# A change to a kernel

A Trainium2 kernel in raw Bass. Each change is traced through the code before it is run; then its result is given, and at the end why.

## The inputs

From the reference program:

~~~python
kernel_name = 'mk_gnn_preln_d4_gnn_r8_c592e9'
~~~

The reference program's inputs, by name, type and shape:

~~~text
x: float32 [2500, 256]
src: int32 [80000]
dst: int32 [80000]
edge_attr_256: float32 [80000, 256]
edge_type_8: int32 [80000]
L0_gnn_W_l: float32 [256, 256]
L0_gnn_W_r: float32 [256, 256]
L0_gnn_b_r: float32 [256]
L1_gnn_W1: float32 [256, 512]
L1_gnn_b1: float32 [512]
L1_gnn_bn_gamma: float32 [512]
L1_gnn_bn_beta: float32 [512]
L1_gnn_W2: float32 [512, 256]
L1_gnn_b2: float32 [256]
L1_gnn_ln_w: float32 [256]
L1_gnn_ln_b: float32 [256]
L1_gnn_gn_w: float32 [256]
L1_gnn_gn_b: float32 [256]
L1_gnn_gn_ms: float32 [256]
L2_gnn_weight: float32 [8, 256, 256]
L2_gnn_bias: float32 [256]
L3_gnn_W: float32 [256, 256]
L3_gnn_a_src: float32 [8, 32]
L3_gnn_a_dst: float32 [8, 32]
L3_gnn_gamma: float32 [256]
L3_gnn_beta: float32 [256]
~~~

## The kernel

This version passes the check below. Parts that the changes do not touch are left out, as marked.

~~~python
from contextlib import ExitStack
import concourse.bass as bass
from concourse import mybir
F32 = mybir.dt.float32
I32 = mybir.dt.int32
F16 = mybir.dt.float16
ALU = mybir.AluOpType
ACT = mybir.ActivationFunctionType
AX = mybir.AxisListType
def gnn_kernel(nc, a, out):
    N, D = a["x"].shape
    E = a["src"].shape[0]
    NW, WN = 20, 125
    GT, TE = 5, 128
    GE = GT * TE
    NG = E // GE
    RING = 5
    assert NW * WN == N and NG * GE == E and NG % RING == 0 and NG <= 128
    R = a["L2_gnn_weight"].shape[0]
    H, HD = a["L3_gnn_a_src"].shape
    DH = D + H
    D1 = a["L1_gnn_W1"].shape[1]
    KD, KH = D // 128, D1 // 128
    NC, CN = 5, N // 5
    EPS = 1e-5
    BIG = 1e30
    SLOPE = 0.2
    WEIGHT_LOADS = 20
    MM_STEPS = {0: 1, 2: R // 2, 3: 1}
    with ExitStack() as ctx:
        def sb(name, shape, dt=F32):
            return ctx.enter_context(nc.sbuf_tensor(name, shape, dt))
        def sem(name):
            return ctx.enter_context(nc.semaphore(name))
        h_table = [nc.dram_tensor(f"h_table{l}", (N, D), F32, kind="Internal").ap() for l in range(2)]
        xt_table = nc.dram_tensor("xt_table", (R * N, D), F32, kind="Internal").ap()
        start_table = nc.dram_tensor("start_table", (NG, GE), F32, kind="Internal").ap()
        hh_table = nc.dram_tensor("hh_table", (N, DH), F32, kind="Internal").ap()
        x = sb("x", [WN, NW, D])
        h = sb("h", [WN, NW, D])
        acc = sb("acc", [WN, NW, DH])
        stats = sb("stats", [WN, NW, 6])
        mean_var = sb("mean_var", [WN, NW, 2])
        rstd = sb("rstd", [WN, NW])
        shift = sb("shift", [WN, NW])
        stage = sb("stage", [128, RING * GT * (DH + D)])
        rows = stage[:, 0:RING * GT * DH].rearrange("p (r j c) -> p r j c", r=RING, j=GT)
        attr = stage[:, RING * GT * DH:].rearrange("p (r j c) -> p r j c", r=RING, j=GT)
        src_idx = sb("src_idx", [128, NG + RING, GT], I32)
        rel_idx = sb("rel_idx", [128, NG + RING, GT], I32)
        dst_f = sb("dst_f", [128, NG, GT])
        slot = sb("slot", [128, RING, GT], I32)
        spans = sb("spans", [1, 2, NG], I32)
        src_f = sb("src_f", [128, NG, GT])
        node_iota = sb("node_iota", [128, N])
        ident = sb("ident", [128, 128])
        ones = sb("ones", [128, 128])
        hT = sb("hT", [128, KD, N])
        scratch = hT[:].rearrange("p k n -> p (k n)")
        onehot_t = scratch[0:WN, 0:GE]
        penalty = scratch[0:WN, GE:2 * GE]
        msg = scratch[:, 2 * GE:2 * GE + GT * DH].rearrange("p (j c) -> p j c", j=GT)
        run = scratch[0:H, 2 * GE + GT * DH:3 * GE + GT * DH]
        tail = stage[:, RING * GT * DH:]
        diag = tail[:, 0:H * TE].rearrange("p (h e) -> p h e", h=H)
        masked = tail[0:WN, H * TE:2 * H * TE].rearrange("p (h e) -> p h e", h=H)
        starts = tail[0:H, 2 * H * TE:2 * H * TE + RING * GE].rearrange("p (r e) -> p r e", r=RING)
        last_f = sb("last_f", [128, NG, GT])
        last_max = sb("last_max", [128, GT, H + 1])
        seen = sb("seen", [WN, 1])
        tile_max = sb("tile_max", [WN, GT, H])
        node_ref = sb("node_ref", [WN, 2 * H])
        score = sb("score", [128, GT, H])
        s_dst = sb("s_dst", [WN, NW, H])
        run_max = sb("run_max", [WN, NW, H])
        decay = sb("decay", [WN, H])
        weight = sb("weight", [128, GT, H])
        z1T = stage[:, 0:KH * N].rearrange("p (k n) -> p k n", k=KH)
        nodes_b = sb("nodes_b", [WN, 2, 2 * D])
        nodesT_b = sb("nodesT_b", [128, 2, 4 * WN])
        onehot = [sb("onehot", [128, GT, WN])[:],
                  nodesT_b[:].rearrange("p b n -> p (b n)")[:, 0:GT * WN].rearrange("p (j n) -> p j n", j=GT)]
        xt_out = hT[0:WN, :, 0:R * D]
        hh_out = sb("hh_out", [WN, 2, DH])
        prod = sb("prod", [WN, 2, D])
        w0 = sb("w0", [128, 2 * KD, D])
        w1 = sb("w1", [128, KD, D1])
        w2 = sb("w2", [128, KH, D])
        w_rel = stage[:, RING * GT * (DH + D) - KD * R * D:].rearrange("p (k r d) -> p k r d", k=KD, r=R)
        w_att = sb("w_att", [128, KD, D])
        bias0 = sb("bias0", [WN, D])
        bias_rel = sb("bias_rel", [WN, D])
        gamma = sb("gamma", [WN, D])
        beta = sb("beta", [WN, D])
        a_src = sb("a_src", [WN, D])
        a_dst = sb("a_dst", [WN, D])
        v1 = sb("v1", [128, 3, KH])
        v2 = sb("v2", [128, 6, KD])
        st1 = sb("st1", [128, KH, NC, 6])
        mv1 = sb("mv1", [128, KH, 2])
        sc1 = sb("sc1", [128, 2, KH])
        st2 = sb("st2", [128, KD, NC, 6])
        mv2 = sb("mv2", [128, KD, 2])
        t2 = sb("t2", [128, 8, KD])
        g1 = sb("g1", [128, 4])
        psum = ctx.enter_context(nc.psum_tensor("psum", [128, 8 * 512], F32))
        bank = [psum[:, 512 * i:512 * i + 512] for i in range(8)]
        raw = stage[0:NG, 0:3 * GE].bitcast(I32).rearrange("p (a e) -> p a e", a=3)
        flt = stage[0:NG, 3 * GE:7 * GE].rearrange("p (a e) -> p a e", a=4)
        starts_g = stage[0:NG, 7 * GE:8 * GE]
        span_f = sb("span_f", [NG, 6])
        bounds = sb("bounds", [128, NW + RING + 1])
        cmp = sb("cmp", [NG, 2, NW - 1])
        rank = sb("rank", [NG, 7])
        src_g, rel_g, pos_g, win_g, above, inside, order = (scratch[0:NG, GE * k:GE * k + GE] for k in range(7))
        spare = stage[0:NG, 0:GE]
        iotas = scratch[:, 7 * GE:7 * GE + (NG * GT + 1 + TE) // 2].bitcast(F16)
        tile_iota, lane_iota = iotas[:, 0:NG * GT], iotas[:, NG * GT + 1:NG * GT + 1 + TE]
        zeros = sb("zeros", [128, 320])
        place_of_group = sb("place_of_group", [NG, 2])
        before = sb("before", [128, 128])
        reach = sb("reach", [NG, NW + 1])
        share = sb("share", [NG, NW])
        total = sb("total", [128, NW])
        offset = sb("offset", [128, NW])
        base = sb("base", [NG, NW + RING])
        moves = sb("moves", [128, 4, NG, GT])
        turn_t = scratch[:, 0:GT * 320].bitcast(F16).rearrange("p (j t) -> p j t", j=GT)
        turn_p = scratch[:, GT * 320:GT * 320 + GT * TE].bitcast(F16).rearrange("p (j k e) -> p j k e", j=GT, k=2)
        s_edges, s_x, s_w, s_const = sem("edges_loaded"), sem("x_loaded"), sem("weights_loaded"), sem("constants_ready")
        s_flt, s_lists_t, s_lists = sem("lists_float"), sem("lists_transposed"), sem("lists_ready")
        s_var = [sem(f"var_ready{l}") for l in range(5)]
        s_std = [sem(f"std_ready{l}") for l in range(5)]
        s_rstd = [sem(f"rstd_ready{l}") for l in range(5)]
        s_h = [sem(f"h_ready{l}") for l in range(4)]
        s_table = [sem(f"table_written{l}") for l in range(2)]
        s_x_new = {l: sem(f"x_new{l}") for l in (2, 3)}
        s_xt = [sem(f"xt_written{b}") for b in range(2)]
        s_hh = [sem(f"hh_written{b}") for b in range(2)]
        s_zero = [sem(f"acc_zero{l}") for l in range(4)]
        s_slot = [sem(f"slot_ready{l}") for l in range(4)]
        s_rows = [[sem(f"rows_gathered{l}_{b}") for b in range(RING)] for l in range(4)]
        s_attr = [sem(f"attr_loaded{b}") for b in range(RING)]
        s_onehot = [sem(f"onehot_ready{l}") for l in range(4)]
        s_sum = [sem(f"group_summed{l}") for l in range(4)]
        s_add, s_relu = sem("rows_added"), sem("rows_relu")
        s_nb, s_nt, s_ntc, s_mm, s_ev = ([sem(f"{n}{l}") for l in range(4)] for n in
                                         ("nodes_staged", "nodes_transposed", "nodesT_ready", "product_ready", "product_taken"))
        s_oht, s_ohtc, s_diag, s_spread, s_ref, s_back, s_arg, s_exp, s_msg, s_dec, s_dexp = (
            sem(n) for n in ("onehot_turned", "onehot_t_ready", "diag_ready", "scores_spread", "node_ref_ready",
                             "refs_at_edges", "exponent_ready", "exp_ready", "msg_ready", "decay_ready", "decay_exp"))
        s_z1p, s_z1, s_st1, s_sd1, s_bn, s_z1n = (sem(n) for n in ("z1_product", "z1_ready", "z1_stats", "z1_std", "bn_ready", "z1_normed"))
        s_z2p, s_z2, s_g = sem("z2_product"), sem("z2_ready"), sem("graph_sums_wanted")
        s_gp, s_sd, s_fin, s_ob, s_obt = sem("graph_sums"), sem("std_wanted"), sem("affine_ready"), sem("out_staged"), sem("out_transposed")
        s_sdr = sem("std_done")
        s_wrel = sem("w_rel_loaded")
        s_pen, s_pent, s_starts = sem("starts_ready"), sem("start_table_written"), [sem(f"starts_loaded{b}") for b in range(RING)]
        s_share, s_prefix, s_digits, s_digits_t, s_moves = (sem(n) for n in ("shares_ready", "shares_summed", "digits_ready", "digits_turned", "moves_ready"))
        s_turn, s_turned, s_perm, s_posi = sem("turns_ready"), sem("edges_turned"), sem("permuted_out"), sem("positions_ready")
# ... lines 160 to 163 left out
        def row_bc(v, n):
            return v.rearrange("(a d) -> a d", a=1).broadcast_to([n, v.shape[0]])
        def pairs(eng, step):
            for b in range(2):
                step(0, b, True)
            with eng.Fori(1, NW // 2) as i:
                for b in range(2):
                    step(i, b, False)
        def rings(eng, step):
            with eng.Fori(0, NG // RING) as i:
                for b in range(RING):
                    step(i, b)
        def each_window(eng, g, first_visit, further_visit, by=0):
            word = eng.value_load(spans[0:1, by, bass.ds(g, 1)], min_val=0, max_val=1024 + 32 * NW + NW - 1)
            why = "the list holds windows of nodes"
            first = nc.s_assert_within(eng.snap(word & 31), 0, NW - 1, skip_runtime_bounds_check_because=why)
            end = nc.s_assert_within(eng.snap((word >> 5) & 31), 1, NW, skip_runtime_bounds_check_because=why)
            mixed = eng.snap(word >> 10) if by == 0 else None
            first_visit(first, mixed)
            with eng.If(eng.snap(end - first) > 1):
                second = nc.s_assert_within(eng.snap(first + 1), 1, NW - 1, skip_runtime_bounds_check_because=why)
                with eng.Fori(second, end) as w:
                    further_visit(w, mixed)
        def ring_before(b):
            return (b - 1) % RING
        class Visits:
            def __init__(self, eng, steps=1):
                self.most = steps * NG * NW + 1
                self.eng, self.reg = eng, eng.alloc_register(f"visits_{nc.next_id()}")
                eng.reg_mov(self.reg, 0)
            def next(self):
                self.eng.reg_add(self.reg, self.reg, 1)
                return self.now()
            def now(self):
                return self.eng.snap(self.reg, min_val=1, max_val=self.most)
        def window(t, w):
            return t[:, bass.ds(w, 1), :].rearrange("p w d -> p (w d)")
        block = ctx.enter_context(nc.Block())
        @block.sync
        def _(sp):
# ... lines 204 to 228 left out
            sp.dma_start(h_table[1].rearrange("(w p) d -> p w d", p=WN), h[:]).then_inc(s_table[1], 16)
            attr_h = a["edge_attr_256"].rearrange("(g j p) d -> g p j d", j=GT, p=TE)
            for b in range(RING):
                sp.dma_start(attr[:, b, :, :], attr_h[b, :, :, :]).then_inc(s_attr[b], 16)
            with sp.Fori(0, NG // RING - 1) as i:
                for b in range(RING):
                    sp.wait_ge(s_add, RING * i + b + 1)
                    sp.dma_start(attr[:, b, :, :],
                                 attr_h[bass.ds(RING * i + RING + b, 1), :, :, :].rearrange("g p j d -> (g p) j d")
                                 ).then_inc(s_attr[b], 16)
            sp.wait_ge(s_z2p, KD * NC)
            for k in range(KD):
                sp.dma_start(w_rel[:, k, :, :], a["L2_gnn_weight"][:, 128 * k:128 * k + 128, :].rearrange("r p d -> p r d")
                             ).then_inc(s_wrel, 16)
            xt_h = xt_table.rearrange("(r w p) d -> w p r d", r=R, p=WN)
            def store_xt(i, b, first):
                sp.wait_ge(s_ev[2], R // 2 * (2 * i + b + 1))
                sp.dma_start(xt_h[bass.ds(2 * i + b, 1), :, :, :].rearrange("w p r d -> (w p) r d"),
                             xt_out[:, b, :].rearrange("p (r d) -> p r d", r=R)).then_inc(s_xt[b], 16)
            pairs(sp, store_xt)
            hh_h = hh_table.rearrange("(w p) d -> w p d", p=WN)
            def store_hh(i, b, first):
                sp.wait_ge(s_ev[3], 2 * i + b + 1)
                sp.dma_start(hh_h[bass.ds(2 * i + b, 1), :, :].rearrange("w p d -> (w p) d"),
                             hh_out[:, b, :]).then_inc(s_hh[b], 16)
            pairs(sp, store_hh)
            def load_starts(g, b):
                sp.dma_start(starts[:, b, :], start_table[bass.ds(g, 1), :].broadcast_to([H, GE])).then_inc(s_starts[b], 16)
            sp.wait_ge(s_x_new[2], 1)
            for b in range(RING):
                load_starts(b, b)
            with sp.Fori(0, NG // RING - 1) as i:
                for b in range(RING):
                    sp.wait_ge(s_slot[3], RING * i + b + RING + 1)
                    load_starts(RING * i + b + RING, b)
            sp.wait_ge(s_x_new[3], 1)
            sp.dma_start(out.rearrange("(w p) d -> p w d", p=WN), x[:]).then_inc(s_out, 16)
            sp.wait_ge(s_out, 16)
        @block.gpsimd
        def _(pool):
            nc.gpsimd.memset(ident[:], 0.0)
            nc.gpsimd.memset(ones[:], 1.0)
            nc.gpsimd.memset(src_idx[:, NG:, :], 0)
            nc.gpsimd.memset(rel_idx[:, NG:, :], 0)
            nc.gpsimd.memset(zeros[:], 0.0)
            nc.gpsimd.iota(place_of_group[:], [[GE - 1, 2]], base=0, channel_multiplier=GE, allow_small_or_imprecise_dtypes=True)
            nc.gpsimd.memset(before[:], 1.0)
            nc.gpsimd.memset(base[:], 0.0)
            nc.gpsimd.iota(tile_iota, [[1, NG * GT]], base=0, channel_multiplier=0, allow_small_or_imprecise_dtypes=True)
            nc.gpsimd.iota(lane_iota, [[1, TE]], base=0, channel_multiplier=0, allow_small_or_imprecise_dtypes=True)
            nc.gpsimd.iota(bounds[:], [[WN, NW + RING + 1]], base=0, channel_multiplier=0, allow_small_or_imprecise_dtypes=True)
            nc.gpsimd.iota(node_iota[:], [[1, N]], base=0, channel_multiplier=0, allow_small_or_imprecise_dtypes=True)
            pool.drain()
            nc.gpsimd.affine_select(out=before[:], in_=before[:], compare_op=ALU.is_gt, fill=0.0, base=0,
                                    pattern=[[1, 128]], channel_multiplier=-1)
            nc.gpsimd.affine_select(out=ident[:], in_=ident[:], compare_op=ALU.not_equal, fill=1.0, base=0,
                                    pattern=[[-1, 128]], channel_multiplier=1).then_inc(s_const, 1)
            nc.gpsimd.memset(acc[:], 0.0).then_inc(s_zero[0], 1)
            pool.wait_ge(s_lists, 1)
            pool.wait_ge(s_pent, 16)
            nc.gpsimd.memset(rows[:, :, :, D:D + 1], 1.0).then_inc(s_zero[0], 1)
            def gathers(l, table, width, written):
                for s, n in written:
                    pool.wait_ge(s, n)
                def step(i, b):
                    pool.wait_ge(s_slot[l], RING * i + b + 1)
                    pool.sem_inc(s_begun, 1)
                    for j in range(GT):
                        pool.indirect_dma_start(rows[:, b, j, 0:width], None, table,
                                                bass.IndirectOffsetOnAxis(ap=slot[:, b, j:j + 1], axis=0)
                                                ).then_inc(s_rows[l][b], 16)
                rings(pool, step)
            gathers(0, h_table[0], D, [(s_table[0], 16)])
            pool.wait_ge(s_nb[0], NW)
            nc.gpsimd.memset(acc[:], 0.0).then_inc(s_zero[1], 1)
            gathers(1, h_table[1], D, [(s_table[1], 16)])
            pool.wait_ge(s_perm, 1)
            nc.gpsimd.iota(moves[:, 2, :, :].rearrange("p g j -> p (g j)"), [[TE, NG * GT]], base=0, channel_multiplier=1,
                           allow_small_or_imprecise_dtypes=True).then_inc(s_posi, 1)
            pool.wait_ge(s_nb[1], NW)
            nc.gpsimd.memset(acc[:], 0.0).then_inc(s_zero[2], 1)
            gathers(2, xt_table, D, [(s_xt[b], 16 * NW // 2) for b in range(2)])
            pool.wait_ge(s_x_new[2], 1)
            nc.gpsimd.memset(acc[:], 0.0).then_inc(s_zero[3], 1)
            gathers(3, hh_table, DH, [(s_hh[b], 16 * NW // 2) for b in range(2)])
        @block.scalar
        def _(act):
            def normed(l):
                act.wait_ge(s_var[l], 1)
                nc.scalar.activation(rstd[:], rstd[:], ACT.Sqrt).then_inc(s_std[l], 1)
                act.wait_ge(s_rstd[l], 1)
                with act.Fori(0, NW) as w:
                    nc.scalar.activation(window(h, w), window(x, w), ACT.Relu,
                                         bias=shift[:, bass.ds(w, 1)], scale=rstd[:, bass.ds(w, 1)]).then_inc(s_h[l], 1)
            def turned(l, blocks):
                def step(i, b, first):
                    act.wait_ge(s_nt[l], 2 * i + b + 1)
                    if not first:
                        act.wait_ge(s_mm[l], MM_STEPS[l] * (2 * i + b - 1))
                    nc.scalar.activation(nodesT_b[:, b, 0:blocks * WN], bank[b][:, 0:blocks * WN], ACT.Copy
                                         ).then_inc(s_ntc[l], 1)
                pairs(act, step)
            normed(0)
            turned(0, 2 * KD)
            normed(1)
            def relu_rows(i, b):
                act.wait_ge(s_add, RING * i + b + 1)
                nc.scalar.activation(rows[:, b, :, 0:D], rows[:, b, :, 0:D], ACT.Relu).then_inc(s_relu, 1)
            rings(act, relu_rows)
            def keep_hT(i, b, first):
                act.wait_ge(s_nt[1], 2 * i + b + 1)
                nc.scalar.activation(hT[:, :, bass.ds(WN * (2 * i + b), WN)],
                                     bank[b][:, 0:KD * WN].rearrange("p (k n) -> p k n", k=KD), ACT.Copy
                                     ).then_inc(s_ntc[1], 1)
# ... lines 343 to 364 left out
            def final_relu(i, b, first):
                if not first:
                    act.wait_ge(s_obt, 2 * i + b - 1)
                for k in range(KD):
                    last = nc.scalar.activation(nodesT_b[:, b, WN * k:WN * k + WN], hT[:, k, bass.ds(WN * (2 * i + b), WN)],
                                                ACT.Relu, bias=t2[:, 7, k:k + 1], scale=t2[:, 6, k:k + 1])
                last.then_inc(s_ob, 1)
# ... lines 372 to 376 left out
            def attention(w, mixed):
                v = visits.next()
                act.wait_ge(s_oht, v)
                nc.scalar.activation(onehot_t[:, 0:4 * TE], bank[0][0:WN, :], ACT.Copy)
                nc.scalar.activation(onehot_t[:, 4 * TE:], bank[1][0:WN, 0:TE], ACT.Copy).then_inc(s_ohtc, 1)
                act.wait_ge(s_dec, v)
                nc.scalar.activation(decay[:], decay[:], ACT.Exp).then_inc(s_dexp, 1)
                act.wait_ge(s_arg, v)
                nc.scalar.activation(weight[:], score[:], ACT.Exp).then_inc(s_exp, 1)
# ... lines 386 to 392 left out
        def _(pe):
            pe.wait_ge(s_const, 1)
            pe.wait_ge(s_flt, 1)
            for i, part in enumerate((flt[:, 0, :], flt[:, 1, :], flt[:, 3, :])):
# ... lines 397 to 403 left out
            pe.wait_ge(s_share, 1)
            nc.tensor.matmul(bank[5][0:NG, 0:NW], before[0:NG, 0:NG], share[:], start=True, stop=True)
            nc.tensor.matmul(bank[5][:, NW:2 * NW], ones[0:NG, :], share[:], start=True, stop=True).then_inc(s_prefix, 1)
            def turn(l, blocks):
                def step(i, b, first):
                    pe.wait_ge(s_nb[l], 2 * i + b + 1)
                    if not first:
                        pe.wait_ge(s_ntc[l], 2 * i + b - 1)
                    for k in range(blocks):
                        last = nc.tensor.transpose(bank[b][:, WN * k:WN * k + WN], nodes_b[:, b, 128 * k:128 * k + 128],
                                                   ident[0:WN, 0:WN])
                    last.then_inc(s_nt[l], 1)
                return step
            def two_steps(first_step, second_step):
                for b in range(2):
                    first_step(0, b, True)
                for b in range(2):
                    second_step(0, b, True)
                with pe.Fori(1, NW // 2) as i:
                    for b in range(2):
                        first_step(i, b, False)
                    for b in range(2):
                        second_step(i, b, False)
            def sums(l, width, ready, after=lambda i, b: None):
                visits = Visits(pe)
                nc.tensor.matmul(bank[6][0:WN, 0:width], ident[:, 0:WN], zeros[:, 0:width], start=True, stop=True).then_inc(s_sum[l], 1)
                def step(i, b):
                    def visit(w, mixed):
                        pe.wait_ge(s_onehot[l], visits.next())
                        for j in range(GT):
                            last = nc.tensor.matmul(bank[6 + b % 2][0:WN, 0:width], onehot[b % 2][:, j, :], rows[:, b, j, 0:width],
                                                    start=(j == 0), stop=(j == GT - 1))
                        last.then_inc(s_sum[l], 1)
                    ready(i, b)
                    each_window(pe, RING * i + b, visit, visit, by=int(l == 2))
                    after(i, b)
# ... lines 440 to 451 left out
            def products0(i, b, first):
                pe.wait_ge(s_ntc[0], 2 * i + b + 1)
                if not first:
                    pe.wait_ge(s_ev[0], 2 * i + b - 1)
                for k in range(2 * KD):
                    last = nc.tensor.matmul(bank[2 + b][0:WN, 0:D], nodesT_b[:, b, WN * k:WN * k + WN], w0[:, k, :],
                                            start=(k == 0), stop=(k == 2 * KD - 1))
                last.then_inc(s_mm[0], 1)
            two_steps(turn(0, 2 * KD), products0)
            HALF = (NG * GT + 1) // 2
            def permute(j_stat, j_mov, start, stop):
                for k in range(2):
                    for part in range(2):
                        n = min(HALF, NG * GT - HALF * part)
                        last = nc.tensor.matmul(bank[2 * k + part][:, 0:n], j_stat(k), j_mov(HALF * part, n), start=start, stop=stop)
                return last
            pe.wait_ge(s_ntc[0], NW)
            pe.wait_ge(s_ev[0], NW)
            permute(lambda k: ident[:], lambda o, n: zeros[:, 0:n], True, False).then_inc(s_turned, 1)
            def permute_group(i, b):
                pe.wait_ge(s_turn, RING * i + b + 1)
                for j in range(GT):
                    last = permute(lambda k: turn_p[:, j, k, :], lambda o, n: turn_t[:, j, o:o + n], False, False)
                last.then_inc(s_turned, 1)
            sums(1, D, lambda i, b: pe.wait_ge(s_relu, RING * i + b + 1), permute_group)
            permute(lambda k: ident[:], lambda o, n: zeros[:, 0:n], False, True).then_inc(s_turned, 1)
            pe.wait_ge(s_perm, 1)
            pairs(pe, turn(1, KD))
            pe.wait_ge(s_ntc[1], NW)
            def z1_chunk(c, first):
                for m in range(KH):
                    if not first:
                        pe.wait_ge(s_z1, KH * (c - 1) + m + 1)
                    for k in range(KD):
                        last = nc.tensor.matmul(bank[2 + m][:, 0:CN], w1[:, k, 128 * m:128 * m + 128],
                                                hT[:, k, bass.ds(CN * c, CN)], start=(k == 0), stop=(k == KD - 1))
                    last.then_inc(s_z1p, 1)
            z1_chunk(0, True)
            with pe.Fori(1, NC) as c:
                z1_chunk(c, False)
            pe.wait_ge(s_z1n, KH)
            def z2_chunk(c, first):
                for m in range(KD):
                    if not first:
                        pe.wait_ge(s_z2, KD * (c - 1) + m + 1)
                    for k in range(KH):
                        last = nc.tensor.matmul(bank[m][:, 0:CN], w2[:, k, 128 * m:128 * m + 128],
                                                z1T[:, k, bass.ds(CN * c, CN)], start=(k == 0), stop=(k == KH - 1))
                    last.then_inc(s_z2p, 1)
            z2_chunk(0, True)
            with pe.Fori(1, NC) as c:
                z2_chunk(c, False)
            for n in range(2):
                pe.wait_ge(s_g, n + 1)
                nc.tensor.matmul(bank[4][:, 0:1], ones[:], g1[:, n:n + 1], start=True, stop=True).then_inc(s_gp, 1)
            def out_back(i, b, first):
                pe.wait_ge(s_ob, 2 * i + b + 1)
                if not first:
                    pe.wait_ge(s_ev[1], 2 * i + b - 1)
                for k in range(KD):
                    last = nc.tensor.transpose(bank[2 + b][0:WN, 128 * k:128 * k + 128],
                                               nodesT_b[:, b, WN * k:WN * k + WN], ident[:])
                last.then_inc(s_obt, 1)
            pairs(pe, out_back)
            def products2(i, b, first):
                pe.wait_ge(s_ntc[2], 2 * i + b + 1)
                for q in range(R // 2):
                    if not (first and b == 0):
                        pe.wait_ge(s_ev[2], R // 2 * (2 * i + b - 1) + q + 1)
                    for k in range(KD):
                        last = nc.tensor.matmul(bank[2 + q][0:WN, :], nodesT_b[:, b, WN * k:WN * k + WN],
                                                w_rel[:, k, 2 * q:2 * q + 2, :].rearrange("p r d -> p (r d)"),
                                                start=(k == 0), stop=(k == KD - 1))
                    last.then_inc(s_mm[2], 1)
# ... lines 526 to 531 left out
            def products3(i, b, first):
                pe.wait_ge(s_ntc[3], 2 * i + b + 1)
                if not first:
                    pe.wait_ge(s_ev[3], 2 * i + b - 1)
                for k in range(KD):
                    last = nc.tensor.matmul(bank[2 + b][0:WN, 0:D], nodesT_b[:, b, WN * k:WN * k + WN], w_att[:, k, :],
                                            start=(k == 0), stop=(k == KD - 1))
                last.then_inc(s_mm[3], 1)
            two_steps(turn(3, KD), products3)
            visits, tiles, fast = Visits(pe), Visits(pe, GT), Visits(pe)
            def weighted_sum(b):
                for j in range(GT):
                    last = nc.tensor.matmul(bank[6 + b % 2][0:WN, 0:DH], onehot[b % 2][:, j, :], msg[:, j, :], start=(j == 0),
                                            stop=(j == GT - 1))
                last.then_inc(s_sum[3], 1)
            def turn_scores(b):
                for j in range(GT):
                    last = nc.tensor.transpose(psum[0:H, 1024 + TE * j:1024 + TE * j + TE], rows[:, b, j, D:DH], ident[:])
                last.then_inc(s_sT, 1)
            def turn_onehots(b):
                for j in range(GT):
                    last = nc.tensor.transpose(bank[j // 4][0:WN, TE * (j % 4):TE * (j % 4) + TE], onehot[b % 2][:, j, :], ident[:])
                last.then_inc(s_oht, 1)
            def highest_by_scan(b):
                u = fast.next()
                pe.wait_ge(s_run, u)
                pe.sem_inc(s_scanned, 1)
                for j in range(GT):
                    last = nc.tensor.transpose(bank[5][:, H * j:H * j + H], run[:, TE * j:TE * j + TE], ident[0:H, 0:H])
                last.then_inc(s_runT, 1)
                pe.wait_ge(s_lastv, u)
                for j in range(GT):
                    last = nc.tensor.matmul(bank[5][0:WN, 64:64 + H + 1], onehot[b % 2][:, j, :], last_max[:, j, :], start=(j == 0), stop=(j == GT - 1))
                last.then_inc(s_nmax, 1)
            def highest_by_mask(b):
                for j in range(GT):
                    pe.wait_ge(s_diag, tiles.next())
                    for q in range(2):
                        last = nc.tensor.matmul(bank[2 + q][0:WN, :], onehot[b % 2][:, j, :],
                                                diag[:, 4 * q:4 * q + 4, :].rearrange("p h e -> p (h e)"), start=True, stop=True)
                    last.then_inc(s_spread, 1)
            nc.tensor.matmul(bank[6][0:WN, 0:DH], ident[:, 0:WN], zeros[:, 0:DH], start=True, stop=True).then_inc(s_sum[3], 1)
            def attention(b, before, apart):
                def visit(w, mixed):
                    v = visits.next()
                    if not apart:
                        pe.wait_ge(s_msg, v)
                        weighted_sum(before)
                    turn_scores(b)
                    pe.wait_ge(s_onehot[3], v)
                    turn_onehots(b)
                    def sum_before():
                        if apart:
                            pe.wait_ge(s_msg, v)
                            weighted_sum(before)
                    with pe.If(mixed > 0):
                        sum_before()
                        highest_by_mask(b)
                    with pe.Else():
                        highest_by_scan(b)
                        sum_before()
                    pe.wait_ge(s_ohtc, v)
                    pe.wait_ge(s_ref, v)
                    for j in range(GT):
                        last = nc.tensor.matmul(bank[4][:, 2 * H * j:2 * H * j + 2 * H], onehot_t[:, TE * j:TE * j + TE],
                                                node_ref[:], start=True, stop=True)
                    last.then_inc(s_back, 1)
                return visit
            def step3(i, b):
                pe.wait_ge(s_rows[3][b], 16 * GT * (i + 1))
                before = ring_before(b)
                each_window(pe, RING * i + b, attention(b, before, before % 2 != b % 2), attention(b, b, False))
            rings(pe, step3)
            pe.wait_ge(s_msg, visits.next())
            weighted_sum(RING - 1)
        @block.vector
        def _(dve):
            V = nc.vector
            dve.wait_ge(s_edges, 48)
            V.tensor_copy(flt[:, 0:3, :], raw[:])
            dve.drain()
            V.tensor_tensor(flt[:, 3, 0:GE - 1], flt[:, 0, 0:GE - 1], flt[:, 0, 1:GE], ALU.not_equal)
            V.memset(flt[:, 3, GE - 1:GE], 1.0).then_inc(s_flt, 1)
            V.scalar_tensor_tensor(rel_g, flt[:, 2, :], float(N), flt[:, 0, :], ALU.mult, ALU.add)
            V.tensor_copy(src_g, flt[:, 1, :])
            dve.drain()
            V.tensor_tensor(flt[:, 2, 0:GE - 1], flt[:, 0, 0:GE - 1], flt[:, 0, 1:GE], ALU.is_gt)
            V.tensor_reduce(span_f[:, 0:1], flt[:, 0, :], AX.X, ALU.min)
            V.tensor_reduce(span_f[:, 1:2], flt[:, 0, :], AX.X, ALU.max)
            dve.drain()
            V.memset(starts_g[:, 0:1], -BIG)
            V.tensor_scalar(starts_g[:, 1:GE], flt[:, 3, 0:GE - 1], -BIG, None, ALU.mult).then_inc(s_pen, 1)
            V.tensor_reduce(rank[:, 6:7], flt[:, 2, 0:GE - 1], AX.X, ALU.max)
            dve.wait_ge(s_const, 1)
            dve.drain()
            def span(windows):
                for q in range(2):
                    V.tensor_scalar(cmp[:, q, :], windows, span_f[:, q:q + 1], None, ALU.is_le)
                dve.drain()
                V.tensor_reduce(rank[:, 0:2], cmp[:], AX.X, ALU.add)
                dve.drain()
                V.tensor_scalar(rank[:, 2:3], rank[:, 1:2], 1.0, 32.0, ALU.add, ALU.mult)
                dve.drain()
                V.tensor_tensor(span_f[:, 2:3], rank[:, 2:3], rank[:, 0:1], ALU.add)
                dve.drain()
            span(bounds[0:NG, 1:NW])
            V.scalar_tensor_tensor(span_f[:, 2:3], rank[:, 6:7], 1024.0, span_f[:, 2:3], ALU.mult, ALU.add).then_inc(s_flt, 1)
            dve.wait_ge(s_lists_t, 1)
            for i, t in enumerate((dst_f, src_idx, last_f)):
                for j in range(GT):
                    q = i * GT + j
                    V.tensor_copy(t[:, 0:NG, j], bank[q // 4][:, 128 * (q % 4):128 * (q % 4) + NG])
            dve.wait_ge(s_lists_t, 2)
            V.tensor_copy(spans[0:1, 0, :], bank[4][0:1, 0:NG]).then_inc(s_lists, 1)
            def statistics(w, of):
                V.bn_stats(stats[:, bass.ds(w, 1), :].rearrange("p w s -> p (w s)"), of)
            def norm(l):
                dve.drain()
                for w in range(NW):
                    V.bn_aggr(mean_var[:, w, :], stats[:, w, :])
                dve.drain()
                V.tensor_scalar_add(rstd[:], mean_var[:, :, 1], EPS).then_inc(s_var[l], 1)
                dve.wait_ge(s_std[l], 1)
                V.reciprocal(rstd[:], rstd[:])
                dve.drain()
                V.scalar_tensor_tensor(shift[:], mean_var[:, :, 0], -1.0, rstd[:], ALU.mult, ALU.mult).then_inc(s_rstd[l], 1)
            def fill_slot(idx, g, b, l):
                V.tensor_copy(slot[:, b, :], idx[:, bass.ds(g, 1), :].rearrange("p g j -> p (g j)")).then_inc(s_slot[l], 1)
            def onehots(g, w, l, q, nodes=dst_f):
                V.tensor_tensor(onehot[q], node_iota[:, bass.ds(w * WN, WN)].rearrange("p (j n) -> p j n", j=1).broadcast_to([128, GT, WN]),
                                nodes[:, bass.ds(g, 1), :].rearrange("p g (j n) -> p (g j) n", n=1).broadcast_to([128, GT, WN]),
                                ALU.is_equal).then_inc(s_onehot[l], 1)
            def window_register():
                reg = dve.alloc_register(f"window_{nc.next_id()}")
                dve.reg_mov(reg, 0)
                return reg
            def held(reg):
                return nc.s_assert_within(dve.snap(reg), 0, NW - 1, skip_runtime_bounds_check_because="it holds a window of nodes")
            def hold(reg, w):
                dve.reg_add(reg, dve.snap(w), 0)
            def sums(l, width, idx, before, after=lambda i, b: None):
                for b in range(RING - 1):
                    fill_slot(idx, b, b, l)
                visits, pending = Visits(dve), window_register()
                nodes = src_f if l == 2 else dst_f
                dve.wait_ge(s_zero[l], 1)
                def add_pending(b):
                    w = held(pending)
                    dve.drain()
                    dve.wait_ge(s_sum[l], visits.now())
                    V.tensor_tensor(acc[:, bass.ds(w, 1), 0:width].rearrange("p w d -> p (w d)"),
                                    acc[:, bass.ds(w, 1), 0:width].rearrange("p w d -> p (w d)"),
                                    bank[6 + b % 2][0:WN, 0:width], ALU.add)
                def step(i, b):
                    g = RING * i + b
                    last = ring_before(b)
                    before(i, b)
                    def first_visit(w, mixed):
                        visits.next()
                        if last % 2 != b % 2:
                            onehots(g, w, l, b % 2, nodes)
                            add_pending(last)
                        else:
                            add_pending(last)
                            onehots(g, w, l, b % 2, nodes)
                        hold(pending, w)
                        fill_slot(idx, g + RING - 1, last, l)
                    def further_visit(w, mixed):
                        visits.next()
                        add_pending(b)
                        onehots(g, w, l, b % 2, nodes)
                        hold(pending, w)
                    each_window(dve, g, first_visit, further_visit, by=int(l == 2))
                    after(i, b)
                rings(dve, step)
                visits.next()
                add_pending(RING - 1)
            dve.wait_ge(s_x, 16)
            with dve.Fori(0, NW) as w:
                statistics(w, window(x, w))
            norm(0)
            V.memset(reach[:, 0:1], float(GE))
            V.memset(reach[:, NW:NW + 1], 0.0)
            with dve.Fori(1, NW) as w:
                V.tensor_scalar(above, src_g, bounds[0:NG, bass.ds(w, 1)], None, ALU.is_ge)
                dve.drain()
                V.tensor_reduce(reach[:, bass.ds(w, 1)], above, AX.X, ALU.add)
                dve.drain()
            V.memset(pos_g, 0.0)
            V.memset(win_g, 0.0)
            dve.drain()
            V.tensor_tensor(share[:], reach[:, 0:NW], reach[:, 1:NW + 1], ALU.subtract).then_inc(s_share, 1)
            dve.wait_ge(s_prefix, 1)
            V.tensor_copy(total[:], bank[5][:, NW:2 * NW])
            dve.drain()
            V.tensor_tensor_scan(offset[:], total[:], zeros[:, 0:NW], 0.0, ALU.add, ALU.add)
            dve.drain()
            V.tensor_tensor(offset[:], offset[:], total[:], ALU.subtract)
            dve.drain()
            V.scalar_tensor_tensor(base[:, 0:NW], bank[5][0:NG, 0:NW], -1.0, offset[0:NG, :], ALU.add, ALU.add)
            dve.drain()
            def rank_edges(i, b):
                if b:
                    return
                w = bass.ds(i, 1)
                V.tensor_scalar(above, src_g, bounds[0:NG, bass.ds(i + 1, 1)], None, ALU.is_ge)
                dve.drain()
                V.scalar_tensor_tensor(inside, src_g, bounds[0:NG, w], above, ALU.is_ge, ALU.subtract)
                V.tensor_tensor(win_g, win_g, above, ALU.add)
                dve.drain()
                V.tensor_tensor_scan(order, inside, zeros[0:NG, 0:1].broadcast_to([NG, GE]), base[:, w], ALU.add, ALU.add)
                dve.drain()
                V.tensor_tensor(order, order, inside, ALU.mult)
# ... lines 745 to 779 left out
            def stage0(i, b, first):
                if not first:
                    dve.wait_ge(s_nt[0], 2 * i + b - 1)
                w = 2 * i + b
                V.tensor_scalar(nodes_b[:, b, 0:D], acc[:, bass.ds(w, 1), 0:D].rearrange("p w d -> p (w d)"),
                                rstd[:, bass.ds(w, 1)], None, ALU.mult)
                V.tensor_copy(nodes_b[:, b, D:2 * D], window(h, w)).then_inc(s_nb[0], 1)
            def take0(i, b, first):
                w = 2 * i + b
                dve.wait_ge(s_mm[0], w + 1)
                V.tensor_tensor(prod[:, b, :], bank[2 + b][0:WN, 0:D], bias0[:], ALU.add).then_inc(s_ev[0], 1)
                dve.drain()
                V.tensor_tensor(window(x, w), window(x, w), prod[:, b, :], ALU.add)
                dve.drain()
                statistics(w, window(x, w))
            dve.wait_ge(s_w, 16 * WEIGHT_LOADS)
            def staged_and_taken(stage_, take):
                for b in range(2):
                    stage_(0, b, True)
                for b in range(2):
                    take(0, b, True)
                with dve.Fori(1, NW // 2) as i:
                    for b in range(2):
                        stage_(i, b, False)
                    for b in range(2):
                        take(i, b, False)
            staged_and_taken(stage0, take0)
            norm(1)
            def add_attr(i, b):
                dve.wait_ge(s_rows[1][b], 16 * GT * (i + 1))
                dve.wait_ge(s_attr[b], 16 * (i + 1))
                V.tensor_tensor(rows[:, b, :, 0:D], rows[:, b, :, 0:D], attr[:, b, :, :], ALU.add).then_inc(s_add, 1)
            def turn_edges(i, b):
                g = RING * i + b
                dve.wait_ge(s_turned, g + 1)
                for j in range(GT):
                    lane, tile, low, high = (moves[:, k, bass.ds(g, 1), j] for k in range(4))
                    V.tensor_scalar(turn_t[:, j, 0:NG * GT], tile_iota, tile, None, ALU.is_equal)
                    V.tensor_scalar(turn_p[:, j, 0, :], lane_iota, lane, low, ALU.is_equal, ALU.mult)
                    last = V.tensor_scalar(turn_p[:, j, 1, :], lane_iota, lane, high, ALU.is_equal, ALU.mult)
                last.then_inc(s_turn, 1)
            sums(1, D, src_idx, add_attr, turn_edges)
            dve.wait_ge(s_turned, NG + 2)
            HALF = (NG * GT + 1) // 2
# ... lines 824 to 828 left out
            def stage1(i, b, first):
                if not first:
                    dve.wait_ge(s_nt[1], 2 * i + b - 1)
                w = 2 * i + b
                V.tensor_tensor(nodes_b[:, b, 0:D], acc[:, bass.ds(w, 1), 0:D].rearrange("p w d -> p (w d)"),
                                window(h, w), ALU.add).then_inc(s_nb[1], 1)
# ... lines 835 to 850 left out
            dve.drain()
            V.tensor_tensor(sc1[:, 1, :], v1[:, 2, :], sc1[:, 1, :], ALU.subtract).then_inc(s_bn, 1)
            with dve.Fori(0, NC) as c:
                for m in range(KD):
# ... lines 855 to 865 left out
            dve.drain()
            V.tensor_scalar(t2[:, 0, :], mean, g1[:, 2:3], None, ALU.subtract)
            dve.drain()
            V.tensor_tensor(t2[:, 1, :], t2[:, 0, :], t2[:, 0, :], ALU.mult)
# ... lines 870 to 885 left out
            dve.drain()
            V.tensor_tensor(t2[:, 4, :], t2[:, 3, :], t2[:, 4, :], ALU.subtract)
            V.tensor_tensor(t2[:, 5, :], t2[:, 2, :], t2[:, 2, :], ALU.mult)
            dve.drain()
# ... lines 890 to 903 left out
            dve.drain()
            V.tensor_tensor(t2[:, 7, :], t2[:, 7, :], t2[:, 1, :], ALU.subtract).then_inc(s_fin, 1)
            def take1(i, b, first):
                w = 2 * i + b
                dve.wait_ge(s_obt, w + 1)
                V.tensor_tensor(prod[:, b, :], bank[2 + b][0:WN, 0:D], window(h, w), ALU.add).then_inc(s_ev[1], 1)
                dve.drain()
                V.tensor_tensor(window(x, w), window(x, w), prod[:, b, :], ALU.add)
                dve.drain()
                statistics(w, window(x, w))
            pairs(dve, take1)
            norm(2)
            def stage_h(l):
                def step(i, b, first):
                    dve.wait_ge(s_h[l], 2 * i + b + 1)
                    if not first:
                        dve.wait_ge(s_nt[l], 2 * i + b - 1)
                    V.tensor_copy(nodes_b[:, b, 0:D], window(h, 2 * i + b)).then_inc(s_nb[l], 1)
                return step
            def take2(i, b, first):
                if not first:
                    dve.wait_ge(s_xt[b], 16 * i)
                for q in range(R // 2):
                    dve.wait_ge(s_mm[2], R // 2 * (2 * i + b) + q + 1)
                    V.tensor_copy(xt_out[:, b, 2 * D * q:2 * D * q + 2 * D], bank[2 + q][0:WN, :]).then_inc(s_ev[2], 1)
# ... lines 929 to 953 left out
            dve.drain()
            V.tensor_tensor(acc[:, :, 0:D], acc[:, :, 0:D], bias_rel[:].rearrange("p (a d) -> p a d", a=1).broadcast_to([WN, NW, D]),
                            ALU.add)
            dve.drain()
# ... lines 958 to 986 left out
            def weigh(b, v):
                dve.wait_ge(s_exp, v)
                V.tensor_copy(msg[:, :, D:DH], weight[:])
                V.tensor_tensor(msg[:, :, 0:D].rearrange("p j (h d) -> p j h d", h=H),
                                rows[:, b, :, 0:D].rearrange("p j (h d) -> p j h d", h=H),
                                weight[:].rearrange("p j (h e) -> p j h e", e=1).broadcast_to([128, GT, H, HD]), ALU.mult
                                ).then_inc(s_msg, 1)
            def shrink(w, v):
                dve.wait_ge(s_dexp, v)
                mine = acc[:, bass.ds(w, 1), :].rearrange("p w d -> p (w d)")
                V.tensor_tensor(heads(mine[:, 0:D]), heads(mine[:, 0:D]),
                                decay[:].rearrange("p (h d) -> p h d", d=1).broadcast_to([WN, H, HD]), ALU.mult)
                V.tensor_tensor(mine[:, D:DH], mine[:, D:DH], decay[:], ALU.mult)
                dve.drain()
            def add(w, b, v):
                mine = acc[:, bass.ds(w, 1), :].rearrange("p w d -> p (w d)")
                dve.wait_ge(s_sum[3], v)
                V.tensor_tensor(mine, mine, bank[6 + b % 2][0:WN, 0:DH], ALU.add)
                dve.drain()
            def attention(i, b):
# ... lines 1007 to 1009 left out
                def scan(u):
                    dve.wait_ge(s_sT, u)
                    V.tensor_tensor_scan(run, starts[:, b, :], psum[0:H, 1024:1024 + GE], -BIG, ALU.add, ALU.max
                                         ).then_inc(s_run, 1)
                def highest_by_scan(v, w_before, weigh_before):
# ... lines 1015 to 1019 left out
                    V.tensor_tensor(last_max[:, :, 0:H], bank[5][:, 0:GT * H].rearrange("p (j h) -> p j h", j=GT),
                                    is_last.broadcast_to([128, GT, H]), ALU.mult)
                    V.tensor_copy(last_max[:, :, H:H + 1], is_last).then_inc(s_lastv, 1)
                    shrink(w_before, v)
# ... lines 1024 to 1027 left out
                def highest_by_mask(v, w_before, weigh_before):
# ... lines 1029 to 1033 left out
                    for j in range(GT):
                        s_src = rows[:, b, j, D:DH].rearrange("p (h e) -> p h e", e=1).broadcast_to([128, H, TE])
                        V.tensor_tensor(diag, ident[:].rearrange("p (h e) -> p h e", h=1).broadcast_to([128, H, TE]), s_src,
                                        ALU.mult).then_inc(s_diag, 1)
                        dve.drain()
                        dve.wait_ge(s_spread, tiles.next())
                        pen = penalty[:, TE * j:TE * j + TE].rearrange("p (h e) -> p h e", h=1).broadcast_to([WN, 4, TE])
                        for q in range(2):
                            V.tensor_tensor(masked[:, 4 * q:4 * q + 4, :],
# ... lines 1043 to 1047 left out
                def visit(before, apart):
                    def body(w, mixed):
# ... lines 1050 to 1055 left out
                        def weigh_before():
                            if apart:
                                weigh(before, v)
# ... lines 1059 to 1070 left out
                        dve.drain()
                        V.tensor_tensor(decay[:], window(run_max, w), node_ref[:, H:2 * H], ALU.subtract).then_inc(s_dec, 1)
                        dve.drain()
                        V.tensor_copy(window(run_max, w), node_ref[:, H:2 * H])
# ... lines 1075 to 1082 left out
                        dve.drain()
                        V.tensor_tensor(score[:], score[:], back[:, :, H:2 * H], ALU.subtract)
                        dve.drain()
                        V.tensor_scalar_min(score[:], score[:], 0.0).then_inc(s_arg, 1)
                        hold(pending, w)
                    return body
                each_window(dve, g, visit(last, last % 2 != b % 2), visit(b, False))
            rings(dve, attention)
# ... lines 1091 to 1099 left out
            V.tensor_tensor(acc[:, :, 0:D].rearrange("p w (h d) -> p w h d", h=H),
                            acc[:, :, 0:D].rearrange("p w (h d) -> p w h d", h=H),
                            s_dst[:].rearrange("p w (h d) -> p w h d", d=1).broadcast_to([WN, NW, H, HD]), ALU.mult)
            dve.drain()
            V.tensor_tensor(h[:], acc[:, :, 0:D], h[:], ALU.add)
# ... lines 1105 to 1111 left out
            dve.drain()
            all_windows = lambda t: t[:].rearrange("p (a d) -> p a d", a=1).broadcast_to([WN, NW, D])
            V.tensor_tensor(h[:], h[:], all_windows(gamma), ALU.mult)
            dve.drain()
# ... lines 1116 to 1122 left out
_INPUTS = ["x", "src", "dst", "edge_attr_256", "edge_type_8", "L0_gnn_W_l", "L0_gnn_W_r", "L0_gnn_b_r", "L1_gnn_W1",
# ... lines 1124 to 1126 left out
_TRANSPOSED = ("L0_gnn_W_l", "L0_gnn_W_r")
def kernel(**inputs):
# ... lines 1129 to 1134 left out
    for name in _INPUTS:
# ... lines 1136 to 1138 left out
        aps[name] = nc.dram_tensor(f"in_{name}", v.shape, mb.dt.from_np(v.dtype), kind="ExternalInput").ap()
    out = nc.dram_tensor("out_x", arrays["in_x"].shape, mb.dt.float32, kind="ExternalOutput").ap()
    gnn_kernel(nc, aps, out)
    r = run(nc, [arrays], core_ids=[0])
    return r.results[0]["out_x"]
~~~

## The check

Each version is built for the chip and then run in the instruction-level simulator with its race detector on. The run must end, and the outputs must be finite and agree with the reference within bounds. A version can fail by a data race, a semaphore race, a deadlock, NaN or inf, wrong values, a read of memory that it has not written, or a refusal by the build. The simulator fills memory that was never written with NaN and refuses most reads of bytes that still belong to an earlier tile.

## Change 1, to the kernel above

~~~diff
--- before.py
+++ after.py
@@ -105,6 +105,7 @@
         g1 = sb("g1", [128, 4])
         psum = ctx.enter_context(nc.psum_tensor("psum", [128, 8 * 512], F32))
         bank = [psum[:, 512 * i:512 * i + 512] for i in range(8)]
+        lane_of = bank[5][:, 0:WN]
         raw = stage[0:NG, 0:3 * GE].bitcast(I32).rearrange("p (a e) -> p a e", a=3)
         flt = stage[0:NG, 3 * GE:7 * GE].rearrange("p (a e) -> p a e", a=4)
         starts_g = stage[0:NG, 7 * GE:8 * GE]
@@ -658,6 +659,13 @@
             def fill_slot(idx, g, b, l):
                 V.tensor_copy(slot[:, b, :], idx[:, bass.ds(g, 1), :].rearrange("p g j -> p (g j)")).then_inc(s_slot[l], 1)
             def onehots(g, w, l, q, nodes=dst_f):
+                if l < 3:
+                    V.scalar_tensor_tensor(onehot[q],
+                                           nodes[:, bass.ds(g, 1), :].rearrange("p g (j n) -> p (g j) n", n=1).broadcast_to([128, GT, WN]),
+                                           bounds[:, bass.ds(w, 1)],
+                                           lane_of.rearrange("p (j n) -> p j n", j=1).broadcast_to([128, GT, WN]),
+                                           ALU.subtract, ALU.is_equal).then_inc(s_onehot[l], 1)
+                    return
                 V.tensor_tensor(onehot[q], node_iota[:, bass.ds(w * WN, WN)].rearrange("p (j n) -> p j n", j=1).broadcast_to([128, GT, WN]),
                                 nodes[:, bass.ds(g, 1), :].rearrange("p g (j n) -> p (g j) n", n=1).broadcast_to([128, GT, WN]),
                                 ALU.is_equal).then_inc(s_onehot[l], 1)
@@ -674,6 +682,8 @@
                     fill_slot(idx, b, b, l)
                 visits, pending = Visits(dve), window_register()
                 nodes = src_f if l == 2 else dst_f
+                V.tensor_copy(lane_of, node_iota[:, 0:WN])
+                dve.drain()
                 dve.wait_ge(s_zero[l], 1)
                 def add_pending(b):
                     w = held(pending)
~~~

### Trace

1. The hunks, in order.
 - Hunk 1 adds `lane_of = bank[5][:, 0:WN]`, a view of PSUM bank 5, 128 partitions, columns 0..124, fp32.
 - Hunk 2 makes `onehots` for l = 0, 1, 2 issue one `scalar_tensor_tensor` over `nodes`, `bounds[:, bass.ds(w, 1)]` and `lane_of`, output `onehot[q]`, increment `s_onehot[l]`, then return.
 - Hunk 3 adds, in the vector engine's `sums`, a copy of `node_iota[:, 0:WN]` to `lane_of` and a drain, before `dve.wait_ge(s_zero[l], 1)`.

2. Size and shape. `lane_of` needs 125 × 4 = 500 bytes of a 2048-byte bank and allocates nothing. GT = 5, WN = 125: `nodes[...]` broadcasts to [128, 5, 125], `lane_of` to [128, 5, 125], and the output has that shape. Only one tensor input lies in PSUM; the Trainium skill's PSUM page allows VectorE at most one. The `[128, 1]` scalar from SBUF has the form already used in `inside, src_g, bounds[0:NG, w]`. The PSUM write is fp32, which that page permits. All operands start at partition 0.

3. Does the formula give the same mask? In `rel_g, flt[:, 2, :], float(N), flt[:, 0, :], ALU.mult, ALU.add` the order is (in0 op0 scalar) op1 in1, so the new line computes (node − bounds[w]) == lane. `nc.gpsimd.iota(bounds[:], [[WN, NW + RING + 1]], base=0, channel_multiplier=0` gives bounds[w] = 125w on all partitions. Node 0 with w = 0 hits lane 0; node 1312 with w = 10 hits lane 62; node 2499 with w = 19 hits lane 124. Node 1249 with w = 10 gives −1 and node 1375 gives 125, neither a lane. Values below 2500 are exact in fp32, so the mask equals the old comparison.

4. Are `bounds` and `node_iota` written first? Both iotas precede `pool.drain()` and the `s_const` increment, and the vector engine has `dve.wait_ge(s_const, 1)` long before `sums`. No printed line rewrites either. The largest w is NW − 1 = 19, inside the 26 columns.

5. Is the new write visible to the first read? The Trainium skill says VectorE's automatic flush does not make same-engine read-after-write safe. Here the explicit `dve.drain()` stands between copy and first `onehots`, so the gap is covered.

6. Layer 0 and bank 5. PE writes columns 0..39 with the two prefix matmuls; `s_prefix` rises on the second, and TensorE matmuls complete in program order. The vector engine waits, reads `total` and `base` from bank 5, and drains after each. `rank_edges`, partly left out, uses SBUF in its visible lines. The call of `sums(0, ...)` and the digit-turning code are left out. In the printed visit, PE waits `s_onehot[l], visits.next()`, so PE work following the loop comes after the last mask has been finished.

7. Layer 1. Does `permute`, interleaved with the visits, reach bank 5? It addresses `bank[2 * k + part]` with k, part in {0, 1}: banks 0 to 3. Group sums use banks 6 and 7, `products0` 2 and 3, turns 0 and 1. Digit turns must have been taken before `turn_edges` consumes `moves`. No visible PE access to bank 5 coincides.

8. After layer 1. `nodes_b` width and `4 * WN` = 2·KD blocks give KD = 2, D = 256. `z1_chunk` writes `bank[2 + m]` for m < KH, possibly bank 5. PE first waits `s_ntc[1], NW`, which follows ACT's wait on `s_nt[1]`, PE's on `s_nb[1]`, and the vector engine's `stage1` after `sums(1)`. The last mask read is therefore done. Overwritten lanes do no harm, because each `sums` copies them again.

9. Layer 2. R = 8 makes `products2` write banks 2..5. Could the lane copy in `sums(2)` meet it? `take2` at w = 19, q = 3 waits `s_mm[2]` ≥ 4·19 + 4 = 80, the last product, then reads bank 5. Four `fill_slot` copies precede the lane copy on the same FIFO engine. In the printed body of PE `sums`, only banks 6 and 7 are written.

10. Layer 3 uses bank 5 in `highest_by_scan`. With l = 3 the old branch runs. PE first waits `s_run`, raised by the vector engine after all layer-2 masks. DVE writes leave the has_written bits alone; each visible later matmul group opens with `start=True`, and transposes overwrite.

11. Counts: each `onehots` still raises `s_onehot[l]` once, and the early return skips the old increment. A trip at g = 0, a further visit, and g = NG − 1 keep their values, as do the `s_sum` waits guarding `onehot[q]` reuse.

12. Weighing. The riskiest access is the lane copy into bank 5 in layer 2, closed by `dve.wait_ge(s_mm[2], R // 2 * (2 * i + b) + q + 1)`. The unseen digit turning leaves some residue. The forecast is a pass.

Verdict before the run: it passes the check (chance of passing: 86 in 100).

### Result

The version passed the check. It also gave the right result on a Trainium2 chip.

## Why change 1 passed

A near version failed with a data race:

~~~text
PsumBankConflict: PSUM bank conflict (core 0): DVE READ(psum) and the earlier PE WRITE(psum) both use PSUM bank 7, partitions 0-31, and nothing orders them: the earlier instruction is PE instruction #29 and engine DVE is only synchronized with PE instructions through #24.
Prior Instruction I-1511 :  PE Matmult out=[dt.float32@psum_set+3584:[[4096, 125], [1, 257]]] in=[dt.float32@stage_set+2376:[[13000, 128], [1, 257]], dt.float32@nodesT_b_set+500:[[1000, 128], [1, 125]]] start_tensor_calc=False stop_tensor_calc=True tile_size=(128, 128) tile_position=(0, 0)  update:S[group_summed0]++1
[cut]
~~~

From that version to this one (the hunks that bear on the fault; 4 others are left out):

~~~diff
--- before.py
+++ after.py
@@ -106,5 +106,5 @@
         psum = ctx.enter_context(nc.psum_tensor("psum", [128, 8 * 512], F32))
         bank = [psum[:, 512 * i:512 * i + 512] for i in range(8)]
-        lane_of = bank[7][:, 384:384 + WN]
+        lane_of = bank[5][:, 0:WN]
         raw = stage[0:NG, 0:3 * GE].bitcast(I32).rearrange("p (a e) -> p a e", a=3)
         flt = stage[0:NG, 3 * GE:7 * GE].rearrange("p (a e) -> p a e", a=4)
@@ -662,9 +660,14 @@
                 V.tensor_copy(slot[:, b, :], idx[:, bass.ds(g, 1), :].rearrange("p g j -> p (g j)")).then_inc(s_slot[l], 1)
             def onehots(g, w, l, q, nodes=dst_f):
-                V.scalar_tensor_tensor(onehot[q],
-                                       nodes[:, bass.ds(g, 1), :].rearrange("p g (j n) -> p (g j) n", n=1).broadcast_to([128, GT, WN]),
-                                       bounds[:, bass.ds(w, 1)],
-                                       lane_of.rearrange("p (j n) -> p j n", j=1).broadcast_to([128, GT, WN]),
-                                       ALU.subtract, ALU.is_equal).then_inc(s_onehot[l], 1)
+                if l < 3:
+                    V.scalar_tensor_tensor(onehot[q],
+                                           nodes[:, bass.ds(g, 1), :].rearrange("p g (j n) -> p (g j) n", n=1).broadcast_to([128, GT, WN]),
+                                           bounds[:, bass.ds(w, 1)],
+                                           lane_of.rearrange("p (j n) -> p j n", j=1).broadcast_to([128, GT, WN]),
+                                           ALU.subtract, ALU.is_equal).then_inc(s_onehot[l], 1)
+                    return
+                V.tensor_tensor(onehot[q], node_iota[:, bass.ds(w * WN, WN)].rearrange("p (j n) -> p j n", j=1).broadcast_to([128, GT, WN]),
+                                nodes[:, bass.ds(g, 1), :].rearrange("p g (j n) -> p (g j) n", n=1).broadcast_to([128, GT, WN]),
+                                ALU.is_equal).then_inc(s_onehot[l], 1)
             def window_register():
                 reg = dve.alloc_register(f"window_{nc.next_id()}")
~~~

The easiest place to break is the lane read inside `sums`. When `last % 2 != b % 2`, `first_visit` issues `onehots` before `add_pending(last)`, and only the latter waits on `s_sum`. The mask therefore reads `lane_of` while PE may still be writing `bank[6 + last % 2]`. `lane_of = bank[5][:, 0:WN]` keeps this right: within each of layers 0 to 2, the printed PE code between that layer's first and last masks writes banks 6 and 7, plus in layer 1 banks 0 to 3 through `permute`, never bank 5.

The near version had `bank[7][:, 384:384 + WN]`. Its message names a PE write at psum offset 3584 = 7 × 512, 257 columns wide. The weights at `nodesT_b_set+500` are 4 × 125, so this is the j = 4 matmul into `onehot[1]`'s group. DVE is synchronized through #24 and the write is #29, five matmuls, one group, later. The DVE read is likely the next group's `lane_of`; the message prints only `READ(psum)`.

Columns 0..256 and 384..508 do not overlap. The deciding rule, from the Trainium skill's PSUM page and the message, counts bank and 32-partition quadrant, not bytes. The `if l < 3` branch keeps layer 3, whose scan uses bank 5, off the lanes.

The trace in hindsight. The forecast was right. Steps 7 and 9 decided it: `permute` reaches banks 0 to 3, and the printed PE `sums` writes only banks 6 and 7, so no mask read in bank 5 meets a matmul. Steps 8 and 10 close the later uses of the bank. The recount holds: 500 bytes, prefix columns 0..39, 26 bounds columns, `s_mm[2]` at 76 + 4 = 80, and KD = 2 with D = 256, which the 257-column matmul fits as D + 1. Step 6 rested partly on left-out lines (digit turning, the call of `sums(0, ...)`); the result settles that doubt for the simulator and for the chip run. The trace did not spell out that `onehots` precedes the `s_sum` wait, the overlap that makes the bank choice matter.

To carry over. When a constant is moved into PSUM for VectorE to read during a pipelined loop, list every bank that TensorE writes, or that ScalarE reads or writes, while those reads are unwaited, and compare by bank and quadrant rather than by columns.
